# A change to a kernel

A Trainium2 kernel in Tile. Each change is traced through the code before it is run; then its result is given, and at the end why.

## The inputs

From the reference program:

~~~python
kernel_name = 'mk_gnn_preln_d2_gnn_r8_45eb65'
~~~

The reference program's inputs, by name, type and shape:

~~~text
x: float32 [12500, 64]
src: int32 [200000]
dst: int32 [200000]
edge_attr_64: float32 [200000, 64]
L0_gnn_W1l: float32 [64, 64]
L0_gnn_W1r: float32 [64, 64]
L0_gnn_b1: float32 [64]
L0_gnn_W2l: float32 [64, 64]
L0_gnn_W2r: float32 [64, 64]
L0_gnn_b2: float32 [64]
L1_gnn_W1: float32 [192, 64]
L1_gnn_b1: float32 [64]
L1_gnn_W2: float32 [64, 64]
L1_gnn_b2: float32 [64]
~~~

## The kernel

This version passes the check below. Parts that the changes do not touch are left out, as marked.

~~~python
from contextlib import ExitStack
from itertools import chain, zip_longest
import concourse.bass as bass
import concourse.tile as tile
from concourse import mybir
from concourse._compat import with_exitstack
from concourse.masks import make_identity
FT = mybir.dt.float32
BF = mybir.dt.bfloat16
I32 = mybir.dt.int32
AF = mybir.ActivationFunctionType
OP = mybir.AluOpType
AX = mybir.AxisListType
P = 128
def find_blocks(tc, work, psum, begin_i, bad, dst, nb, blk, win):
    nc = tc.nc
    E = dst.shape[0]
    R = 80
    C = E // R
    F = 500
    d = work.tile([R, C], I32, name="find_d")
    nc.sync.dma_start(d, dst.rearrange("(r c) -> r c", c=C))
    n = work.tile([R, 2], I32, name="find_n")
# ... lines 24 to 28 left out
    down = work.tile([R, C], BF, name="find_down")
# ... lines 30 to 32 left out
    flags = work.tile([R, 1], FT, name="find_flags")
    nc.vector.tensor_reduce(flags, down, AX.X, OP.max)
    yield
    q = work.tile([R, C], I32, name="find_q")
    nc.vector.tensor_scalar(q, d, blk.bit_length() - 1, None, op0=OP.arith_shift_right)
    yield
    qb = work.tile([R, C], BF, name="find_qb")
    nc.vector.tensor_copy(qb, q)
    yield
    ids_i = work.tile([R, nb], I32, name="find_ids_i")
    nc.gpsimd.iota(ids_i, pattern=[[1, nb]], base=0, channel_multiplier=0)
    ids = work.tile([R, nb], FT, name="find_ids")
    nc.vector.tensor_copy(ids, ids_i)
    own_i = work.tile([R, 1], I32, name="find_own_i")
    nc.gpsimd.iota(own_i, pattern=[[0, 1]], base=0, channel_multiplier=1)
    own = work.tile([R, 1], FT, name="find_own")
    nc.vector.tensor_copy(own, own_i)
    first = work.tile([R, 1], FT, name="find_first")
    nc.vector.tensor_copy(first, q[:, 0:1])
    less = work.tile([R, nb], FT, name="find_less")
    nc.vector.tensor_scalar(less, ids, first, None, op0=OP.is_gt)
    ones = work.tile([R, R], FT, name="find_ones")
    nc.vector.memset(ones, 1.0)
    pn = psum.tile([R, nb], FT, name="find_pn")
    nc.tensor.matmul(pn, ones, less, start=True, stop=True)
    yield
    pick = work.tile([R, nb], BF, name="find_pick")
    nc.vector.tensor_scalar(pick, pn, -1.0, own, op0=OP.add, op1=OP.is_equal)
    pm = psum.tile([nb, 1], FT, name="find_pm")
    nc.tensor.matmul(pm, less, ones[:, 0:1], start=True, stop=True)
    row = work.tile([nb, C], FT, name="find_row")
    for k in range(0, C, F):
        yield
        pr = psum.tile([nb, F], FT, name="find_pr", bufs=2)
# ... lines 67 to 69 left out
    s = work.tile([nb, 3], FT, name="find_s")
# ... lines 71 to 74 left out
    ident = work.tile([P, P], FT, name="find_ident")
    make_identity(nc, ident)
    pt = psum.tile([1, P], FT, name="find_pt")
# ... lines 78 to 80 left out
    line = work.tile([1, nb + 1], FT, name="find_line")
    nc.vector.tensor_scalar(line[:, 0:nb], pt[:, 0:nb], 0.0, None, op0=OP.max)
    nc.vector.memset(line[:, nb:], float(E))
    begin = work.tile([1, nb], FT, name="find_begin")
    nc.vector.tensor_scalar(begin, line[:, 0:nb], float(E - win), None, op0=OP.min)
    nc.vector.tensor_copy(begin_i, begin)
    many = work.tile([1, nb], FT, name="find_many")
# ... lines 88 to 90 left out
    pf = psum.tile([1, P], FT, name="find_pf")
    nc.tensor.transpose(pf[:, :R], flags, ident[:R, :R])
    yield
    f = work.tile([1, 1], FT, name="find_f")
# ... lines 95 to 115 left out
):
    nc = tc.nc
    N, D = x.shape
    E = src.shape[0]
    BLK = 2 * P
    NB = -(-N // BLK)
    NP = NB * BLK
    FULL = N // BLK
    REST = N - FULL * BLK
    CH = 7
    assert NB % CH == 0 and REST % 2 == 0
    D3 = 3 * D
    W3 = D3 + 1
    T = 34
    TG = T // 2
    WIN = P * T
    S = P
    BIG = 1024.0
    J = 4
    BJ = -(-NB // J)
    TABLES = (*range(1, J), 0)
    order = [B for j in TABLES for B in range(j, NB, J)]
    place = {B: f for f, B in enumerate(order)}
    EROWS = S * NB * BJ
    G = 4
    G3 = 4
    PART = 16
    consts = ctx.enter_context(tc.tile_pool(name="consts", bufs=1))
    dram = ctx.enter_context(tc.tile_pool(name="dram", bufs=1, space=bass.MemoryType.DRAM))
    begin_i = consts.tile([1, NB], I32, name="begin_i")
    bad = consts.tile([1, 1], FT, name="bad")
    first = ExitStack()
    first_in = first.enter_context(tc.tile_pool(name="first_in", bufs=1))
    xs_all = [first_in.tile([P, CH, 2, D], FT, name=f"xs{s}") for s in range(NB // CH)]
# ... lines 150 to 157 left out
    find_work = first.enter_context(tc.tile_pool(name="find", bufs=1))
    find_psum = first.enter_context(tc.tile_pool(name="find_ps", bufs=1, space=bass.MemoryType.PSUM))
# ... lines 160 to 162 left out
    ZW = per // NB
    zero = consts.tile([P, ZW], FT, name="zero")
    nc.gpsimd.memset(zero, 0.0)
    ident = consts.tile([P, P], FT, name="ident")
    make_identity(nc, ident)
    ident_b = consts.tile([P, P], BF, name="ident_b")
    nc.vector.tensor_copy(ident_b, ident)
    local = consts.tile([P, 2, P, 2], BF, name="local")
    nid = consts.tile([P, 2], FT, name="nid")
    with tc.tile_pool(name="ints", bufs=1) as ints:
        local_i = ints.tile([P, 2, P, 2], I32, name="local_i")
        nc.gpsimd.iota(local_i, pattern=[[1, 2], [2, P], [0, 2]], base=1, channel_multiplier=0)
        nc.vector.tensor_copy(local, local_i)
        nid_i = ints.tile([P, 2], I32, name="nid_i")
# ... lines 177 to 179 left out
    wsr = consts.tile([P, 2, 2, D], FT, name="wsr")
    we = consts.tile([P, 2, D], FT, name="we")
    wo = consts.tile([P, 2, D], FT, name="wo")
# ... lines 183 to 185 left out
    with tc.tile_pool(name="raw", bufs=1) as raws, \
            tc.tile_pool(name="raw_ps", bufs=1, space=bass.MemoryType.PSUM) as raw_ps:
        for n, (l, r) in enumerate(((w1l, w1r), (w2l, w2r))):
            raw = raws.tile([D, 2, D], FT, name=f"wraw{n}")
            nc.scalar.dma_start(raw[:, 0], l)
            nc.scalar.dma_start(raw[:, 1], r)
            p = raw_ps.tile([P, D], FT, name="pW", bufs=2)
            nc.tensor.transpose(p, raw.rearrange("o a d -> o (a d)"), ident[:D, :D])
            w = consts.tile([P, D], FT, name=f"wcat{n}")
            nc.vector.tensor_copy(w, p)
            wcat.append(w)
    for n, h in enumerate((slice(0, D), slice(D, P))):
        nc.scalar.dma_start(wsr[h, n, 0], lw1[0:D])
        nc.scalar.dma_start(wsr[h, n, 1], lw1[D:2 * D])
        nc.scalar.dma_start(we[h, n], lw1[2 * D:3 * D])
        nc.scalar.dma_start(wo[h, n], lw2)
    for n, b in enumerate((b1, b2, lb1, lb2)):
        t = consts.tile([P, D], FT, name=f"bias{n}")
        nc.scalar.dma_start(t, b.partition_broadcast(P))
        bias.append(t)
    terms = [dram.tile([EROWS, D], FT, name=f"terms{j}") for j in range(J)]
    srow_b = dram.tile([NB, NB * S], BF, name="srow_b")
    srow_k = dram.tile([NB, NB * S], BF, name="srow_k")
    drow_k = dram.tile([NB, NB * S], BF, name="drow_k")
    x2_mem = dram.tile([NP, D], FT, name="x2_mem")
    b_mem = dram.tile([NP, D3], BF, name="b_mem")
    def zeros():
        n = 2
        for k in range(0, NB, n):
            m = min(n, NB - k)
            for j in range(J):
                nc.sync.dma_start(terms[j].rearrange("(p n r) d -> p n (r d)", p=P, n=NB)[:, k:k + m],
                                  zero.unsqueeze(1).to_broadcast([P, m, ZW]))
                yield
    clearing = zeros()
    ta = consts.tile([P, NB, 2, D3], BF, name="ta")
    CELLS = NB * NB
    scol = consts.tile([P, CELLS + 1], BF, name="scol")
    dcol = consts.tile([P, CELLS + 1], BF, name="dcol")
    nc.vector.memset(scol[:, CELLS:], 0.0)
    nc.vector.memset(dcol[:, CELLS:], 0.0)
    RB = 7
    rcnt = consts.tile([P, NB, 2], FT, name="rcnt")
    def of_block(ap, B):
        return ap[B * BLK:(B + 1) * BLK].rearrange("(p h) d -> p h d", h=2)
    def node_rows(ap, B, sb):
        if B < FULL:
            return of_block(ap, B), sb
        return ap[FULL * BLK:N].rearrange("(p h) d -> p h d", h=2), sb[:REST // 2]
    def bc(ap, n):
        return ap.unsqueeze(len(ap.shape)).to_broadcast([*ap.shape, n])
    def rows(b, n):
        return b.unsqueeze(1).to_broadcast([P, n, D])
    def layernorm_relu(work, o, v, n):
        st = work.tile([P, 3, n], FT, name=f"ln_st{n}")
        nc.vector.tensor_reduce(st[:, 0], v, AX.X, OP.add)
        nc.vector.tensor_scalar(st[:, 0], st[:, 0], 1.0 / D, None, op0=OP.mult)
        xc = work.tile([P, n, D], FT, name=f"ln_xc{n}")
        nc.vector.tensor_sub(xc, v, bc(st[:, 0], D))
        yield
        sq = work.tile([P, n, D], FT, name=f"ln_sq{n}")
        nc.scalar.activation(sq, xc, AF.Square)
        yield
        nc.vector.tensor_reduce(st[:, 1], sq, AX.X, OP.add)
        nc.vector.tensor_scalar(st[:, 1], st[:, 1], 1.0 / D, 1e-5, op0=OP.mult, op1=OP.add)
        yield
        nc.scalar.activation(st[:, 2], st[:, 1], AF.Sqrt)
        yield
        nc.vector.reciprocal(st[:, 1], st[:, 2])
        nc.vector.tensor_mul(sq, xc, bc(st[:, 1], D))
        yield
        nc.scalar.activation(o, sq, AF.Relu)
    def three(work, o, v, sub):
        n = v.shape[1]
        r = work.tile([P, n, D], FT, name=f"three_r{n}", bufs=3)
        nc.scalar.copy(o[:, :, 0:D], v)
        yield
        sub(r, v, o[:, :, 0:D])
        yield
        nc.scalar.copy(o[:, :, D:2 * D], r)
        yield
        sub(o[:, :, 2 * D:], r, o[:, :, D:2 * D])
    def edge_terms(work, psum):
        loads = []
        for q in (*range(BJ - 3), BJ - 1, BJ - 3, BJ - 2):
            blocks = range(q * J, min(q * J + J, NB))
            step = 3 if len(blocks) == J else 4
            loads += [(blocks, t0, min(step, TG - t0)) for t0 in range(0, TG, step)]
        def load(blocks, t0, m):
            n = len(blocks)
            e = work.tile([P, J, 3, 2 * D], FT, name="edges")
            ev = e.rearrange("p j c d -> p (j c) d").rearrange("p (a c) d -> p a c d", a=n if n == J else 1)
            for i, B in enumerate(blocks):
                s = nc.sync.value_load(begin_i[0:1, B:B + 1], min_val=0, max_val=E - WIN)
                a = edge[bass.ds(s, WIN)].rearrange("(p t) d -> p t d", t=T)
                nc.sync.dma_start(ev[:, i, 0:m].rearrange("p c d -> p (c d)"),
                                  a[:, 2 * t0:2 * (t0 + m)].rearrange("p t d -> p (t d)"))
            return ev
        ahead = load(*loads[0])
        for at, (blocks, t0, m) in enumerate(loads):
            n = len(blocks)
            ev = ahead
            if n == J:
                units = [[(i, t0 + c, ev[:, i, c]) for i in range(n)] for c in range(m)]
            else:
                units = [[(0, t0 + c, ev[:, 0, c]) for c in range(m)]]
            for u, unit in enumerate(units):
                k = len(unit)
                pt = psum.tile([P, 4, P], FT, name="pX", bufs=2)
                for c, (_, _, a) in enumerate(unit):
                    nc.tensor.transpose(pt[:, c], a, ident)
                et = work.tile([P, 4, P], FT, name="edges_t")
                nc.scalar.copy(et[:, :k], pt[:, :k])
                if u == 0 and at + 1 < len(loads):
                    ahead = load(*loads[at + 1])
                yield
                pm = psum.tile([P, 4, 2, D], FT, name="pX", bufs=2)
                for c in range(k):
                    nc.tensor.matmul(pm[:, c], et[:, c], we, start=True, stop=True)
                yield
                o = work.tile([P, 4, 2, D], FT, name="terms_o", bufs=4)
                nc.scalar.copy(o[:, :k], pm[:, :k])
                for h in range(2):
                    for c, (i, tg, _) in enumerate(unit):
                        B = blocks[i]
                        t = 2 * tg + h
                        nc.gpsimd.indirect_dma_start(
                            out=terms[B % J][:], out_offset=bass.IndirectOffsetOnAxis(
                                ap=pos[:, B, t:t + 1], axis=0),
                            in_=o[:, c, h], in_offset=None,
                            bounds_check=EROWS - 1, oob_is_err=False)
                        if c % 2 == 1:
                            yield
    class Beside:
        def __init__(self, steps, pace):
            self.steps, self.pace, self.due = steps, pace, 0.0
        def passed(self, us):
            self.due += us
            while self.due >= self.pace and self.steps is not None:
                self.due -= self.pace
                if next(self.steps, self) is self:
                    self.steps = None
        def rest(self):
            while self.steps is not None:
                self.passed(self.pace)
    class Line:
        def __init__(self):
            self.all = []
        def tick(self, new=None):
            if new is not None:
                self.all.append(new)
            self.all = [g for g in self.all if next(g, self) is not self]
        def finish(self):
            while self.all:
                self.tick()
    def features():
        def some(work, s):
            h = work.tile([P, 2 * CH, D], FT, name="h1", bufs=3)
            yield from layernorm_relu(work, h, xs_all[s].rearrange("p b h d -> p (b h) d"), 2 * CH)
            yield from three(work, ta[:, s * CH:(s + 1) * CH].rearrange("p b h d -> p (b h) d"), h,
                             nc.gpsimd.tensor_sub)
        with tc.tile_pool(name="in", bufs=3) as work:
            line = Line()
            for s in range(NB // CH):
                line.tick(some(work, s))
                next(finding, None)
                next(clearing, None)
                line.tick()
                next(finding, None)
                next(clearing, None)
            while line.all:
                line.tick()
                next(finding, None)
                next(clearing, None)
            for _ in finding:
                pass
    features()
    first.close()
    psum_x = ctx.enter_context(tc.tile_pool(name="psum_x", bufs=1, space=bass.MemoryType.PSUM))
    terms_in = ExitStack()
    terms_work = terms_in.enter_context(tc.tile_pool(name="terms", bufs=2, side="right"))
    pos = terms_work.tile([P, NB, T], I32, name="pos", bufs=1)
    beside = Beside(edge_terms(terms_work, psum_x), 10.4 / 6)
    def cells():
        work = stage.enter_context(tc.tile_pool(name="cells", bufs=2))
        psum = stage.enter_context(tc.tile_pool(name="cells_ps", bufs=1, space=bass.MemoryType.PSUM))
        def made(name, shape, dtype, pattern, base, mul):
            i = made_in.tile(shape, I32, name=f"{name}_i")
            nc.gpsimd.iota(i, pattern=pattern, base=base, channel_multiplier=mul)
            o = work.tile(shape, dtype, name=name, bufs=1)
            nc.vector.tensor_copy(o, i)
            return o
        with tc.tile_pool(name="made", bufs=1, side="right") as made_in:
# ... lines 379 to 383 left out
        own = work.tile([P, NB, 2], BF, name="own", bufs=1)
        nc.vector.tensor_scalar(own, diag, 0.0, None, op0=OP.is_equal)
        lead = work.tile([P, P], BF, name="lead", bufs=1)
# ... lines 387 to 389 left out
        ones = work.tile([P, P], BF, name="ones", bufs=1)
        nc.vector.memset(ones, 1.0)
        before = [work.tile([NB, T + 2], BF, name=f"before{n}", bufs=1) for n in range(2)]
        for b in before:
            nc.vector.memset(b, 0.0)
        flat_ones = work.tile([NB, T], FT, name="flat_ones", bufs=1)
        nc.vector.memset(flat_ones, 1.0)
        kv = work.tile([P, NB, T], BF, name="kv", bufs=1)
        slo = work.tile([P, NB, T], BF, name="slo", bufs=1)
        dlo = work.tile([P, NB, T], BF, name="dlo", bufs=1)
        rank = work.tile([P, NB, T], FT, name="rank", bufs=1)
        def edges_in(B0):
            B1 = B0 + CH
            i = work.tile([P, 2, CH, T], I32, name="ids_i")
            for B in range(B0, B1):
                s = nc.sync.value_load(begin_i[0:1, B:B + 1], min_val=0, max_val=E - WIN)
                for n, ap in enumerate((src, dst)):
                    nc.sync.dma_start(i[:, n, B - B0], ap[bass.ds(s, WIN)].rearrange("(p t) -> p t", t=T))
            yield
            yield
            f = work.tile([P, 2, CH, T], FT, name="ids_f")
            nc.vector.tensor_sub(f[:, 0], i[:, 1], off[:, B0:B1].to_broadcast([P, CH, T]))
            nc.vector.tensor_copy(dlo[:, B0:B1], f[:, 0])
            nc.vector.tensor_scalar(f[:, 1], f[:, 0], 0.5, None, op0=OP.is_gt)
            nc.vector.scalar_tensor_tensor(f[:, 1], f[:, 0], BLK + 0.5, f[:, 1], op0=OP.is_lt, op1=OP.mult)
            hi = work.tile([P, CH, T], I32, name="ids_hi")
# ... lines 416 to 419 left out
        def pairs(a):
            return a.rearrange("p (g c) -> p g c", c=2)
        def mid(a, n):
            return a.unsqueeze(2).to_broadcast([a.shape[0], a.shape[1], n, 2])
        def lead_(a, n):
            return a.unsqueeze(1).to_broadcast([a.shape[0], n, a.shape[1], 2])
        def flat(a):
            return a.rearrange("p g k c -> p g (k c)")
        def sort(B):
            v = work.tile([P, TG, 3, NB, 2], BF, name="hot3", bufs=4)
# ... lines 430 to 432 left out
            many = psum.tile([NB, T], FT, name="pH")
# ... lines 434 to 440 left out
            w = work.tile([NB, TG, NB, 2], BF, name="wide")
            nc.vector.tensor_mul(w, mid(pairs(b[:, 0:T]), NB), lead_(own[:NB], TG))
            sums = []
            for g0 in range(0, TG, 5):
                g1 = min(g0 + 5, TG)
                p = psum.tile([P, 5, NB, 2], FT, name="pR", bufs=4)
# ... lines 447 to 454 left out
            r = work.tile([P, T], BF, name="rank_b")
            nc.vector.tensor_scalar(r, rank[:, B], BIG, None, op0=OP.add)
            hot = work.tile([P, TG, S, 2], BF, name="hot_r")
            nc.vector.tensor_tensor(hot, mid(pairs(r), S), lead_(rexp, TG), op=OP.is_equal)
            q = work.tile([P, T], FT, name="pos_f")
# ... lines 460 to 463 left out
            p = psum.tile([P, S], FT, name="pC")
            for g in range(TG):
                for c in range(2):
                    nc.tensor.matmul(p[:2 * NB], v[:, g, 1:3, :, c].rearrange("p v k -> p (v k)"), hot[:, g, :, c],
                                     start=g + c == 0, stop=g + c == TG)
            o = work.tile([2 * NB, S], BF, name="rows_o", bufs=3)
            nc.scalar.copy(o, p[:2 * NB])
            f = place[B]
            nc.sync.dma_start(srow_b[B].rearrange("(k s) -> k s", s=S), o[0:NB])
# ... lines 473 to 475 left out
            pt = psum.tile([P, 2, NB], BF, name="pC")
            nc.tensor.transpose(pt.rearrange("p v k -> p (v k)"), o, ident_b[:2 * NB, :2 * NB])
            nc.scalar.copy(scol[:, 0:CELLS].rearrange("p (k f) -> p k f", f=NB)[:, :, f], pt[:, 0])
            nc.scalar.copy(dcol[:, B * NB:(B + 1) * NB], pt[:, 1])
        for _ in edges_in(0):
            pass
        for _ in range(2):
            next(clearing, None)
        stages, coming = [], iter(())
        CLEAR = 18
        for B in range(NB + 5):
            if B % CH == 3 and B + 4 < NB:
                coming = edges_in(B + 4)
            next(coming, None)
            if B < NB:
                stages.append(sort(B))
            if B == CLEAR:
                for _ in clearing:
                    pass
            for age in (4, 3, 0, 2, 1):
                if 0 <= B - age < NB:
                    next(stages[B - age], None)
                next(clearing, None)
                if B >= CLEAR:
                    beside.passed(12.0 / 5)
        over = work.tile([P, NB, T], BF, name="over", bufs=1)
        nc.vector.tensor_scalar(over, rank, S - BIG - 0.5, None, op0=OP.is_gt)
        nc.vector.scalar_tensor_tensor(over, rank, -0.5, over, op0=OP.is_lt, op1=OP.mult)
        most = work.tile([P, 2], FT, name="most", bufs=1)
        nc.vector.tensor_reduce(most[:, 0:1], over.rearrange("p b t -> p (b t)"), AX.X, OP.max)
        p = psum.tile([P, S], FT, name="pC")
        nc.tensor.transpose(p[0:1], most[:, 0:1], ident)
        nc.vector.tensor_reduce(most[0:1, 1:2], p[0:1], AX.X, OP.max)
        nc.vector.tensor_max(bad, bad, most[0:1, 1:2])
    with ExitStack() as stage:
        cells()
    later_on = ctx.enter_context(tc.tile_pool(name="later_on", bufs=1))
    tb = later_on.tile([P, NB, 2, D3], BF, name="tb")
    def wait_rows(work, name, mem, c0, c1):
        t = work.tile([P, PART * S], BF, name=name)
        flat = mem.rearrange("a b -> (a b)")
        nc.sync.dma_start(t[:, :(c1 - c0) * S], flat[c0 * S:c1 * S].partition_broadcast(P))
        return t
    def turned(work, name, r, n):
        o = work.tile([P, 2, PART * S], BF, name=name)
        def steps():
            for h in range(2):
                nc.vector.tensor_scalar(o[:, h, :n * S], r[:, :n * S], nid[:, h:h + 1], None, op0=OP.is_equal)
                yield
        return o, steps()
    def hot(work, cols, bufs, g=G):
        o = work.tile([P, g // 2, 2 * P, 2], BF, name="hot", bufs=bufs)
        n = cols.shape[1] // 2
        nc.vector.tensor_tensor(
            o[:, :n],
            cols.rearrange("p (g c) -> p g c", c=2).unsqueeze(2).to_broadcast([P, n, 2 * P, 2]),
            local.rearrange("p h q c -> p (h q) c").unsqueeze(1).to_broadcast([P, n, 2 * P, 2]),
            op=OP.is_equal)
        return o
    class Sums:
        def __init__(self, psum):
            self.psum, self.acc = psum, {}
        def add(self, o, r, a, z):
            done = None
            for i in range(a, z):
                c, (B, k) = i - a, divmod(i, NB)
                if k == 0:
                    self.acc[B] = self.psum.tile([P, 2, 2 * P], FT, name="acc")
                for h in range(2):
                    nc.tensor.matmul(self.acc[B][:, h, :W3], o[:, c // 2, h * P:(h + 1) * P, c % 2],
                                     r[:, c, 0:W3], start=k + h == 0, stop=k == NB - 1 and h == 1,
                                     skip_group_check=True)
                if k == NB - 1:
                    done = B
            return done
    turn = [0]
    def rows_with_one(pool):
        made = [pool.tile([P, G, W3 + 1], BF, name=f"rows{n}", bufs=1) for n in range(RB)]
        for r in made:
            nc.vector.memset(r[:, :, D3:], 1.0)
        def next_rows():
            turn[0] += 1
            return made[turn[0] % RB]
        return next_rows
    def parts(g):
        for c0 in range(0, CELLS, PART):
            c1 = min(c0 + PART, CELLS)
            yield c0, c1, [(a, min(a + g, c1)) for a in range(c0, c1, g)]
    def even(a, z):
        return slice(a, z + (z - a) % 2)
    psum = ctx.enter_context(tc.tile_pool(name="sums_ps", bufs=2, space=bass.MemoryType.PSUM))
    sums = Sums(psum)
    layers = ExitStack()
    work = layers.enter_context(tc.tile_pool(name="layers", bufs=2))
    next_rows = rows_with_one(work)
    line = Line()
    def conv(layer, table, w, b, finish, B, acc):
        v = work.tile([P, 2, W3], FT, name="sums")
        nc.scalar.copy(v, acc[:, :, :W3])
        yield
        m = work.tile([P, 2, 2, D], FT, name="both")
        t = table[:, B]
        nc.vector.tensor_add(m[:, :, 1], t[:, :, 0:D], t[:, :, D:2 * D])
        nc.vector.tensor_add(m[:, :, 1], m[:, :, 1], t[:, :, 2 * D:])
        nc.vector.tensor_add(m[:, :, 0], v[:, :, 0:D], v[:, :, D:2 * D])
        nc.vector.tensor_add(m[:, :, 0], m[:, :, 0], v[:, :, 2 * D:D3])
        if layer == 0:
            c = work.tile([P, 2], FT, name="cnt")
            nc.vector.tensor_scalar(c, v[:, :, D3], 1.0, None, op0=OP.max)
            nc.vector.reciprocal(rcnt[:, B], c)
        nc.vector.tensor_mul(m[:, :, 0], m[:, :, 0], bc(rcnt[:, B], D))
        yield
        pt = psum_x.tile([P, 4, P], FT, name="pX", bufs=2)
        for h in range(2):
            nc.tensor.transpose(pt[:, h], m[:, h].rearrange("p a d -> p (a d)"), ident)
        ct = work.tile([P, 2, P], FT, name="both_t")
        nc.scalar.copy(ct, pt[:, :2])
        yield
        po = psum_x.tile([P, 8, D], FT, name="pX", bufs=2)
        for h in range(2):
            nc.tensor.matmul(po[:, h], ct[:, h], w, start=True, stop=True)
        o = work.tile([P, 2, D], FT, name="conv")
        nc.vector.tensor_add(o, po[:, :2], rows(b, 2))
        yield
        yield from finish(B, o)
    def after_conv1(B, o):
        g = work.tile([P, 2, D], FT, name="g", bufs=3)
        nc.scalar.activation(g, o, AF.Relu)
        yield from three(work, tb[:, B], g, nc.vector.tensor_sub)
    def after_conv2(B, o):
        v = work.tile([P, 2, D], FT, name="x2", bufs=3)
# ... lines 607 to 613 left out
        h = work.tile([P, 2, D], FT, name="h2")
# ... lines 615 to 617 left out
        pt = psum_x.tile([P, 4, P], FT, name="pX", bufs=2)
        nc.tensor.transpose(pt[:, 0], h.rearrange("p h d -> p (h d)"), ident)
        ht = work.tile([P, P], FT, name="h2_t")
        nc.scalar.copy(ht, pt[:, 0])
        yield
        po = psum_x.tile([P, 4, P], FT, name="pX", bufs=2)
        nc.tensor.matmul(po[:, 0:2], ht, wsr, start=True, stop=True)
        ab = work.tile([P, 2, 2, D], FT, name="ab", bufs=3)
        nc.scalar.copy(ab[:, 0], po[:, 0:2, :D])
        nc.vector.tensor_add(ab[:, 1], po[:, 0:2, D:], rows(bias[2], 2))
        yield
        last = B >= NB - 2
        b = tb[:, B] if last else work.tile([P, 2, D3], BF, name="b_out", bufs=3)
        for _ in zip_longest(three(work, ta[:, B], ab[:, 0], nc.vector.tensor_sub),
                             three(work, b, ab[:, 1], nc.vector.tensor_sub)):
            yield
        yield
        if not last:
            nc.sync.dma_start(of_block(b_mem, B), b)
    def some_cells(layer, t, c0, a, z):
        n = z - a
        table = (ta, tb)[layer]
        p = psum.tile([P, 2, 512], FT, name="got")
        for c in range(n):
            for h in range(2):
                nc.tensor.matmul(p[:, c // 2, c % 2 * D3:(c % 2 + 1) * D3],
                                 t[:, h, (a - c0 + c) * S:(a - c0 + c + 1) * S],
                                 table[:, (a + c) % NB, h], start=h == 0, stop=h == 1,
                                 skip_group_check=True)
        o = hot(work, dcol[:, even(a, z)], 4)
        g = next_rows()
        if n == G:
            nc.scalar.copy(g[:, :, :D3].rearrange("p (a c) d -> p a c d", c=2),
                           p[:, :, :2 * D3].rearrange("p a (c d) -> p a c d", c=2))
        else:
            for c in range(n):
                nc.scalar.copy(g[:, c, :D3], p[:, c // 2, c % 2 * D3:(c % 2 + 1) * D3])
        yield
        yield
        B = sums.add(o, g, a, z)
        if B is not None:
            yield from conv(layer, table, wcat[layer], bias[layer],
                            (after_conv1, after_conv2)[layer], B, sums.acc[B])
    def ahead(todo, load, turn):
        loaded = [load(p) for p in todo[:2]]
        made = {0: turn(todo[0], loaded[0])}
        for _ in made[0][1]:
            pass
        for i, p in enumerate(todo):
            if i + 2 < len(todo):
                loaded.append(load(todo[i + 2]))
            if i + 1 < len(todo):
                made[i + 1] = turn(todo[i + 1], loaded[i + 1])
            yield p, made[i][0], made[i + 1][1] if i + 1 < len(todo) else iter(())
            if i + 1 < len(todo):
                for _ in made[i + 1][1]:
                    pass
    again = [(s, min(s + CH, NB - 2)) for s in range(0, NB - 2, CH)]
    todo = [(layer, *p) for layer in range(2) for p in parts(G)]
    for (layer, c0, c1, part), t, coming in ahead(
            todo, lambda p: wait_rows(work, "srow", srow_b, p[1], p[2]),
            lambda p, r: turned(work, "turned", r, p[2] - p[1])):
        for a, z in part:
            line.tick(some_cells(layer, t, c0, a, z))
            next(coming, None)
            beside.passed((z - a) * (0.37, 0.375)[layer])
            while layer and again and z - (CELLS - NB) >= again[0][1]:
                B0, B1 = again.pop(0)
                nc.sync.dma_start(tb[:, B0:B1],
                                  b_mem[B0 * BLK:B1 * BLK].rearrange("(b p h) d -> p b h d", p=P, h=2))
# ... lines 688 to 691 left out
    work = ctx.enter_context(tc.tile_pool(name="last", bufs=2))
    def final(K, acc):
        v = work.tile([P, 2, W3], FT, name="sums")
        nc.scalar.copy(v, acc[:, :, :W3])
        xv = work.tile([P, 2, D], FT, name="x2")
        nc.sync.dma_start(xv, of_block(x2_mem, K))
        yield
        c = work.tile([P, 3, 2], FT, name="cnt")
        nc.vector.tensor_scalar(c[:, 0], v[:, :, D3], 1.0, None, op0=OP.max)
        nc.vector.reciprocal(c[:, 1], c[:, 0])
        nc.vector.tensor_scalar(c[:, 2], v[:, :, D3], 1.0, None, op0=OP.min)
        m = work.tile([P, 2, D], FT, name="mean")
        nc.vector.tensor_add(m, v[:, :, 0:D], v[:, :, D:2 * D])
        nc.vector.tensor_add(m, m, v[:, :, 2 * D:D3])
        nc.vector.tensor_mul(m, m, bc(c[:, 1], D))
        o = work.tile([P, 2, D], FT, name="conv")
# ... lines 708 to 710 left out
        pt = psum_x.tile([P, 4, P], FT, name="pX", bufs=2)
        nc.tensor.transpose(pt[:, 0], m.rearrange("p h d -> p (h d)"), ident)
        mt = work.tile([P, P], FT, name="m_t")
        nc.scalar.copy(mt, pt[:, 0])
        yield
        po = psum_x.tile([P, 8, D], FT, name="pX", bufs=2)
        nc.tensor.matmul(po[:, 0:2], mt, wo, start=True, stop=True)
        yield
        nc.vector.tensor_add(o, o, po[:, 0:2])
        yield
        yield
        a, t = node_rows(out, K, o)
        nc.sync.dma_start(a, t)
    hbuf = [work.tile([P, G3, W3 + 1], FT, name=f"hidden{n}", bufs=1) for n in range(6)]
    for t in hbuf:
        nc.vector.memset(t[:, :, D3:], 1.0)
    def upper(t):
        return t.bitcast(BF).rearrange("p g (w c) -> p g w c", c=2)[:, :, :, 1]
    def messages(e, p, ts, td, c0, a, z):
        n = z - a
        for c in range(n):
            K, f = divmod(a + c, NB)
            B = order[f]
            at = slice((a - c0 + c) * S, (a - c0 + c + 1) * S)
            for i, (lt, rt) in enumerate(((ts[:, 0, at], ta[:, K, 0]), (ts[:, 1, at], ta[:, K, 1]),
                                          (td[:, 0, at], tb[:, B, 0]), (td[:, 1, at], tb[:, B, 1]))):
                nc.tensor.matmul(p[:, c], lt, rt[:, 0:2 * D], start=i == 0, stop=False, skip_group_check=True)
                nc.tensor.matmul(p[:, c, 0:D], lt, rt[:, 2 * D:], start=False, stop=i == 3, skip_group_check=True)
        yield
        y = work.tile([P, G3, D], FT, name="y", bufs=4)
        for K in range(a // NB, (z - 1) // NB + 1):
            i, j = max(a, K * NB), min(z, K * NB + NB)
            nc.vector.tensor_add(y[:, i - a:j - a], p[:, i - a:j - a, 0:D], e[K][:, i - K * NB:j - K * NB])
        nc.vector.tensor_add(y[:, :n], p[:, :n, D:], y[:, :n])
        yield
        turn[0] += 1
        w = hbuf[turn[0] % len(hbuf)]
        nc.scalar.activation(w[:, :n, 0:D], y[:, :n], AF.Relu)
        yield
        for i in range(2):
            j = slice(i * D, i * D + D)
            nc.gpsimd.tensor_sub(w[:, :n, (i + 1) * D:(i + 2) * D], w[:, :n, j], upper(w)[:, :n, j])
        o = hot(work, scol[:, even(a, z)], 4, G3)
        yield
        yield
        K = sums.add(o, upper(w), a, z)
        if K is not None:
            yield from final(K, sums.acc[K])
    line = Line()
    e = {}
    def edges_of(p):
        c0, c1 = p[0], p[1]
        for K in range((c0 + NB - 1) // NB, (c1 - 1) // NB + 1):
            e[K] = work.tile([P, NB, D], FT, name="terms_in")
            f = 0
            for j in TABLES:
                n = len(range(j, NB, J))
                nc.sync.dma_start(
                    e[K][:, f:f + n].rearrange("p b d -> p (b d)"),
                    terms[j].rearrange("(s k b) d -> s k (b d)", k=NB, b=BJ)[:, K, 0:n * D])
                f += n
    def turned_both(p, r):
        edges_of(p)
        n = p[1] - p[0]
        ts, s = turned(work, "turned", r[0], n)
        td, d = turned(work, "turned_d", r[1], n)
        return (ts, td), chain(s, d)
    for (c0, c1, part), (ts, td), coming in ahead(
            list(parts(G3)), lambda p: (wait_rows(work, "srow", srow_k, p[0], p[1]),
                                        wait_rows(work, "drow", drow_k, p[0], p[1])), turned_both):
        for n, (a, z) in enumerate(part):
            if n % 2 == 0:
                pair = psum.tile([P, 2, 512], FT, name="got")
            p = pair[:, n % 2].rearrange("p (c d) -> p c d", c=G)
            line.tick(messages(e, p, ts, td, c0, a, z))
            for _ in range(1):
                next(coming, None)
    line.finish()
    bad_out = dram.tile([1, 1], I32, name="bad_out")
    bad_i = consts.tile([1, 1], I32, name="bad_i")
# ... lines 791 to 793 left out
def general_path(tc, x, src, dst, edge, w1l, w1r, b1, w2l, w2r, b2, lw1, lb1, lw2, lb2, out):
    nc = tc.nc
    N, D = x.shape
    E = src.shape[0]
    Q = 125
    EC, NC = E // Q, N // Q
    assert EC * Q == E and NC * Q == N
    SP_ROWS = N + P
    W = D + 1
    with ExitStack() as ctx:
        keep = ctx.enter_context(tc.tile_pool(name="g_keep", bufs=1))
        work = ctx.enter_context(tc.tile_pool(name="g_work", bufs=1))
        dram = ctx.enter_context(tc.tile_pool(name="g_dram", bufs=1, space=bass.MemoryType.DRAM))
        psum = ctx.enter_context(tc.tile_pool(name="g_psum", bufs=1, space=bass.MemoryType.PSUM))
        ident = keep.tile([P, P], FT, name="g_ident")
        make_identity(nc, ident)
        before_i = keep.tile([P, P], I32, name="g_before_i")
        nc.gpsimd.iota(before_i, pattern=[[-1, P]], base=0, channel_multiplier=1)
        before = keep.tile([P, P], FT, name="g_before")
        nc.vector.tensor_scalar(before, before_i, 0, None, op0=OP.is_gt)
        spare_i = keep.tile([P, 1], I32, name="g_spare_i")
        nc.gpsimd.iota(spare_i, pattern=[[0, 1]], base=N, channel_multiplier=1)
        spare = keep.tile([P, 1], FT, name="g_spare")
        nc.vector.tensor_copy(spare, spare_i)
        ids = {}
        for name, ap in (("src", src), ("dst", dst)):
            t = keep.tile([Q, EC], I32, name=f"g_{name}")
            nc.sync.dma_start(t, ap.rearrange("(q c) -> q c", c=EC))
            ids[name] = t
        ones = keep.tile([Q, 1], FT, name="g_ones")
        nc.vector.memset(ones, 1.0)
        zeros = keep.tile([Q, W], FT, name="g_zeros")
        nc.vector.memset(zeros, 0.0)
        def transposed(o, a):
            m = a.shape[0]
            p = psum.tile([P, P], FT, name="g_pt")
            nc.tensor.transpose(p[:D, :m], a, ident[:m, :m])
            nc.vector.tensor_copy(o, p[:D, :m])
        weights = []
        for n, w in enumerate((w1l, w1r, w2l, w2r)):
            raw = work.tile([D, D], FT, name="g_raw")
            nc.sync.dma_start(raw, w)
            t = keep.tile([D, D], FT, name=f"g_w{n}")
            transposed(t, raw)
            weights.append(t)
        for n, w in enumerate((lw1[0:D], lw1[D:2 * D], lw1[2 * D:3 * D], lw2)):
            t = keep.tile([D, D], FT, name=f"g_lw{n}")
# ... lines 841 to 844 left out
        for n, b in enumerate((b1, b2, lb1, lb2)):
            t = keep.tile([Q, D], FT, name=f"g_bias{n}")
            nc.sync.dma_start(t, b.partition_broadcast(Q))
            bias.append(t)
        tab = {k: dram.tile([N, D], FT, name=f"g_{k}") for k in ("h", "g", "x2", "a", "b")}
        sums = [dram.tile([SP_ROWS, W], FT, name=f"g_sum{k}") for k in range(3)]
        def rows(ap, i):
            return ap.rearrange("(c q) d -> c q d", q=Q)[bass.ds(i, 1)].rearrange("c q d -> (c q) d")
        def load(ap, i, name):
            t = work.tile([Q, ap.shape[1]], FT, name=name)
            nc.sync.dma_start(t, rows(ap, i))
            return t
        def times(pairs):
            turned = []
            for k, (a, _) in enumerate(pairs):
                t = work.tile([D, Q], FT, name=f"g_turned{k}")
                transposed(t, a)
                turned.append(t)
            p = psum.tile([Q, D], FT, name="g_pm")
            for k, (_, w) in enumerate(pairs):
                nc.tensor.matmul(p, turned[k], w, start=k == 0, stop=k == len(pairs) - 1)
            return p
        def layernorm_relu(o, v):
            st = work.tile([Q, 3], FT, name="g_st")
            xc = work.tile([Q, D], FT, name="g_xc")
            sq = work.tile([Q, D], FT, name="g_sq")
            nc.vector.tensor_reduce(st[:, 0:1], v, AX.X, OP.add)
            nc.vector.tensor_scalar(st[:, 0:1], st[:, 0:1], 1.0 / D, None, op0=OP.mult)
            nc.vector.tensor_scalar(xc, v, st[:, 0:1], None, op0=OP.subtract)
            nc.vector.tensor_mul(sq, xc, xc)
            nc.vector.tensor_reduce(st[:, 1:2], sq, AX.X, OP.add)
            nc.vector.tensor_scalar(st[:, 1:2], st[:, 1:2], 1.0 / D, 1e-5, op0=OP.mult, op1=OP.add)
            nc.scalar.activation(st[:, 2:3], st[:, 1:2], AF.Sqrt)
            nc.vector.reciprocal(st[:, 1:2], st[:, 2:3])
            nc.vector.tensor_scalar(o, xc, st[:, 1:2], 0.0, op0=OP.mult, op1=OP.max)
        def column(name, c, dtype):
            t = work.tile([Q, 1], dtype, name=f"g_{name}_{dtype.name if hasattr(dtype, 'name') else str(dtype)[-3:]}")
            nc.vector.tensor_copy(t, ids[name][:, bass.ds(c, 1)])
            return t
        def take(table, idx, name):
            t = work.tile([Q, D], FT, name=name)
            nc.gpsimd.indirect_dma_start(
                out=t[:, :], out_offset=None, in_=table[:],
                in_offset=bass.IndirectOffsetOnAxis(ap=idx[:, :], axis=0))
            return t
        def add_rows(table, key, c, r):
            f = column(key, c, FT)
            pi = psum.tile([Q, Q], FT, name="g_pi")
            nc.tensor.transpose(pi, f.to_broadcast([Q, Q]), ident[:Q, :Q])
            sel = work.tile([Q, Q], FT, name="g_sel")
            nc.vector.tensor_scalar(sel, pi, f, None, op0=OP.is_equal)
            m = work.tile([Q, Q], FT, name="g_selm")
            nc.vector.tensor_mul(m, sel, before[:Q, :Q])
            st = work.tile([Q, 2], FT, name="g_adds")
# ... lines 899 to 902 left out
            idx = work.tile([Q, 1], I32, name="g_addi")
            nc.vector.tensor_copy(idx, st[:, 1:2])
            pa = psum.tile([Q, W], FT, name="g_pa")
            nc.tensor.matmul(pa, sel, r, start=True, stop=True)
            pay = work.tile([Q, W], FT, name="g_pay")
# ... lines 908 to 911 left out
        with tc.For_i(0, NC, 1) as i:
            v = load(x, i, "g_v")
            h = work.tile([Q, D], FT, name="g_h_t")
# ... lines 915 to 921 left out
        def sage(table, total, w_l, w_r, b, finish):
            with tc.For_i(0, EC, 1) as c:
                r = work.tile([Q, W], FT, name="g_r")
# ... lines 925 to 928 left out
            with tc.For_i(0, NC, 1) as i:
                v = load(total[0:N], i, "g_total")
                h = load(table, i, "g_v")
                k = work.tile([Q, 2], FT, name="g_cnt")
                nc.vector.tensor_scalar(k[:, 0:1], v[:, D:], 1.0, None, op0=OP.max)
                nc.vector.reciprocal(k[:, 1:2], k[:, 0:1])
                m = work.tile([Q, D], FT, name="g_mean")
                nc.vector.tensor_scalar(m, v[:, :D], k[:, 1:2], None, op0=OP.mult)
                p = times(((m, w_l), (h, w_r)))
                o = work.tile([Q, D], FT, name="g_conv")
                nc.vector.tensor_add(o, p, b)
                finish(i, o)
        def first(i, o):
            g = work.tile([Q, D], FT, name="g_h_t")
            nc.scalar.activation(g, o, AF.Relu)
            nc.sync.dma_start(rows(tab["g"], i), g)
        def second(i, o):
# ... lines 946 to 948 left out
            h = work.tile([Q, D], FT, name="g_h_t")
            layernorm_relu(h, v)
            for k, w in (("a", ws), ("b", wd)):
                p = times(((h, w),))
                t = work.tile([Q, D], FT, name="g_out_t")
# ... lines 954 to 960 left out
        with tc.For_i(0, EC, 1) as c:
            e = work.tile([Q, D], FT, name="g_edge")
# ... lines 963 to 968 left out
            r = work.tile([Q, W], FT, name="g_r")
# ... lines 970 to 972 left out
        with tc.For_i(0, NC, 1) as i:
            v = load(sums[2][0:N], i, "g_total")
            x2 = load(tab["x2"], i, "g_v")
            k = work.tile([Q, 3], FT, name="g_cnt")
# ... lines 977 to 979 left out
            m = work.tile([Q, D], FT, name="g_mean")
            nc.vector.tensor_scalar(m, v[:, :D], k[:, 1:2], None, op0=OP.mult)
            p = times(((m, wo),))
            o = work.tile([Q, D], FT, name="g_conv")
# ... lines 984 to 987 left out
def kernel_body(tc, *args):
    with tc.manual_schedule():
        bad = fast_path(tc, *args)
    nc = tc.nc
    with tc.tile_pool(name="which", bufs=1) as pool:
        t = pool.tile([1, 1], I32, name="bad_t")
        nc.sync.dma_start(t, bad)
        again = nc.values_load(t[0:1, 0:1], min_val=0, max_val=1)
    with tc.If(again != 0):
        general_path(tc, *args)
_INS = ['x', 'src', 'dst', 'edge_attr_64', 'L0_gnn_W1l', 'L0_gnn_W1r', 'L0_gnn_b1', 'L0_gnn_W2l',
        'L0_gnn_W2r', 'L0_gnn_b2', 'L1_gnn_W1', 'L1_gnn_b1', 'L1_gnn_W2', 'L1_gnn_b2']
_OUTS = [((12500, 64), 'float32')]
def kernel(**inputs):
# ... lines 1002 to 1008 left out
    for name in _INS:
        a = _np.ascontiguousarray(inputs[name])
        arrays[f"in_{name}_dram"] = a
        args.append(nc.dram_tensor(f"in_{name}_dram", a.shape, _mybir.dt.from_np(a.dtype), kind="ExternalInput").ap())
    for i, (shape, dtype) in enumerate(_OUTS):
        dt = _mybir.dt.from_np(_np.dtype(dtype))
        args.append(nc.dram_tensor(f"out_{i}_dram", shape, dt, kind="ExternalOutput").ap())
# ... lines 1016 to 1018 left out
    got = tuple(r.results[0][f"out_{i}_dram"] for i in range(len(_OUTS)))
    return got[0]
~~~

## The check

Each version is built for the chip and then run in the instruction-level simulator with its race detector on. The run must end, and the outputs must be finite and agree with the reference within bounds. A version can fail by a data race, a semaphore race, a deadlock, NaN or inf, wrong values, a read of memory that it has not written, or a refusal by the build. The simulator fills memory that was never written with NaN and refuses most reads of bytes that still belong to an earlier tile. Tile gives a tile its slot at its first write; tiles of one tag take their slots in the order in which the code first writes them, while other ready work may be reordered; a deadlock over slots is found when the kernel is built.

## Change 1, to the kernel above

~~~diff
--- before.py
+++ after.py
@@ -281,6 +281,19 @@
                 nc.sync.dma_start(ev[:, i, 0:m].rearrange("p c d -> p (c d)"),
                                   a[:, 2 * t0:2 * (t0 + m)].rearrange("p t d -> p (t d)"))
             return ev
+        def scatter(o, blocks, unit):
+            for h in range(2):
+                for c, (i, tg, _) in enumerate(unit):
+                    B = blocks[i]
+                    t = 2 * tg + h
+                    nc.gpsimd.indirect_dma_start(
+                        out=terms[B % J][:], out_offset=bass.IndirectOffsetOnAxis(
+                            ap=pos[:, B, t:t + 1], axis=0),
+                        in_=o[:, c, h], in_offset=None,
+                        bounds_check=EROWS - 1, oob_is_err=False)
+                    if c % 2 == 1:
+                        yield
+        before = iter(())
         ahead = load(*loads[0])
         for at, (blocks, t0, m) in enumerate(loads):
             n = len(blocks)
@@ -294,28 +307,30 @@
                 pt = psum.tile([P, 4, P], FT, name="pX", bufs=2)
                 for c, (_, _, a) in enumerate(unit):
                     nc.tensor.transpose(pt[:, c], a, ident)
+                if u == 0 and at + 1 < len(loads):
+                    ahead = load(*loads[at + 1])
+                yield
                 et = work.tile([P, 4, P], FT, name="edges_t")
                 nc.scalar.copy(et[:, :k], pt[:, :k])
-                if u == 0 and at + 1 < len(loads):
-                    ahead = load(*loads[at + 1])
+                next(before, None)
+                yield
+                next(before, None)
                 yield
                 pm = psum.tile([P, 4, 2, D], FT, name="pX", bufs=2)
                 for c in range(k):
                     nc.tensor.matmul(pm[:, c], et[:, c], we, start=True, stop=True)
+                next(before, None)
                 yield
+                next(before, None)
+                yield
+                for _ in before:
+                    pass
                 o = work.tile([P, 4, 2, D], FT, name="terms_o", bufs=4)
                 nc.scalar.copy(o[:, :k], pm[:, :k])
-                for h in range(2):
-                    for c, (i, tg, _) in enumerate(unit):
-                        B = blocks[i]
-                        t = 2 * tg + h
-                        nc.gpsimd.indirect_dma_start(
-                            out=terms[B % J][:], out_offset=bass.IndirectOffsetOnAxis(
-                                ap=pos[:, B, t:t + 1], axis=0),
-                            in_=o[:, c, h], in_offset=None,
-                            bounds_check=EROWS - 1, oob_is_err=False)
-                        if c % 2 == 1:
-                            yield
+                before = scatter(o, blocks, unit)
+                yield
+        for _ in before:
+            pass
     class Beside:
         def __init__(self, steps, pace):
             self.steps, self.pace, self.due = steps, pace, 0.0
@@ -570,6 +585,7 @@
     next_rows = rows_with_one(work)
     line = Line()
     def conv(layer, table, w, b, finish, B, acc):
+        yield
         v = work.tile([P, 2, W3], FT, name="sums")
         nc.scalar.copy(v, acc[:, :, :W3])
         yield
@@ -588,12 +604,14 @@
         pt = psum_x.tile([P, 4, P], FT, name="pX", bufs=2)
         for h in range(2):
             nc.tensor.transpose(pt[:, h], m[:, h].rearrange("p a d -> p (a d)"), ident)
+        yield
         ct = work.tile([P, 2, P], FT, name="both_t")
         nc.scalar.copy(ct, pt[:, :2])
         yield
         po = psum_x.tile([P, 8, D], FT, name="pX", bufs=2)
         for h in range(2):
             nc.tensor.matmul(po[:, h], ct[:, h], w, start=True, stop=True)
+        yield
         o = work.tile([P, 2, D], FT, name="conv")
         nc.vector.tensor_add(o, po[:, :2], rows(b, 2))
         yield
@@ -617,16 +635,18 @@
         nc.sync.dma_start(of_block(x2_mem, B), v)
         pt = psum_x.tile([P, 4, P], FT, name="pX", bufs=2)
         nc.tensor.transpose(pt[:, 0], h.rearrange("p h d -> p (h d)"), ident)
+        yield
         ht = work.tile([P, P], FT, name="h2_t")
         nc.scalar.copy(ht, pt[:, 0])
         yield
         po = psum_x.tile([P, 4, P], FT, name="pX", bufs=2)
         nc.tensor.matmul(po[:, 0:2], ht, wsr, start=True, stop=True)
+        yield
         ab = work.tile([P, 2, 2, D], FT, name="ab", bufs=3)
         nc.scalar.copy(ab[:, 0], po[:, 0:2, :D])
         nc.vector.tensor_add(ab[:, 1], po[:, 0:2, D:], rows(bias[2], 2))
         yield
-        last = B >= NB - 2
+        last = B >= NB - 3
         b = tb[:, B] if last else work.tile([P, 2, D3], BF, name="b_out", bufs=3)
         for _ in zip_longest(three(work, ta[:, B], ab[:, 0], nc.vector.tensor_sub),
                              three(work, b, ab[:, 1], nc.vector.tensor_sub)):
@@ -637,21 +657,19 @@
     def some_cells(layer, t, c0, a, z):
         n = z - a
         table = (ta, tb)[layer]
-        p = psum.tile([P, 2, 512], FT, name="got")
-        for c in range(n):
-            for h in range(2):
-                nc.tensor.matmul(p[:, c // 2, c % 2 * D3:(c % 2 + 1) * D3],
-                                 t[:, h, (a - c0 + c) * S:(a - c0 + c + 1) * S],
-                                 table[:, (a + c) % NB, h], start=h == 0, stop=h == 1,
-                                 skip_group_check=True)
-        o = hot(work, dcol[:, even(a, z)], 4)
         g = next_rows()
-        if n == G:
-            nc.scalar.copy(g[:, :, :D3].rearrange("p (a c) d -> p a c d", c=2),
-                           p[:, :, :2 * D3].rearrange("p a (c d) -> p a c d", c=2))
-        else:
-            for c in range(n):
-                nc.scalar.copy(g[:, c, :D3], p[:, c // 2, c % 2 * D3:(c % 2 + 1) * D3])
+        for c in range(0, n, 2):
+            m = min(2, n - c)
+            p = psum.tile([P, 512], FT, name="got", bufs=4)
+            for i in range(c, c + m):
+                for h in range(2):
+                    nc.tensor.matmul(p[:, (i - c) * D3:(i - c + 1) * D3],
+                                     t[:, h, (a - c0 + i) * S:(a - c0 + i + 1) * S],
+                                     table[:, (a + i) % NB, h], start=h == 0, stop=h == 1,
+                                     skip_group_check=True)
+            nc.scalar.copy(g[:, c:c + m, :D3], p[:, :m * D3].rearrange("p (c d) -> p c d", c=m))
+        o = hot(work, dcol[:, even(a, z)], 5)
+        yield
         yield
         yield
         B = sums.add(o, g, a, z)
@@ -672,7 +690,7 @@
             if i + 1 < len(todo):
                 for _ in made[i + 1][1]:
                     pass
-    again = [(s, min(s + CH, NB - 2)) for s in range(0, NB - 2, CH)]
+    again = [(s, min(s + CH, NB - 3)) for s in range(0, NB - 3, CH)]
     todo = [(layer, *p) for layer in range(2) for p in parts(G)]
     for (layer, c0, c1, part), t, coming in ahead(
             todo, lambda p: wait_rows(work, "srow", srow_b, p[1], p[2]),
@@ -778,10 +796,8 @@
     for (c0, c1, part), (ts, td), coming in ahead(
             list(parts(G3)), lambda p: (wait_rows(work, "srow", srow_k, p[0], p[1]),
                                         wait_rows(work, "drow", drow_k, p[0], p[1])), turned_both):
-        for n, (a, z) in enumerate(part):
-            if n % 2 == 0:
-                pair = psum.tile([P, 2, 512], FT, name="got")
-            p = pair[:, n % 2].rearrange("p (c d) -> p c d", c=G)
+        for a, z in part:
+            p = psum.tile([P, 512], FT, name="got", bufs=4).rearrange("p (c d) -> p c d", c=G)
             line.tick(messages(e, p, ts, td, c0, a, z))
             for _ in range(1):
                 next(coming, None)
~~~

### Trace

1. The diff, hunk by hunk.
- `edge_terms`: the scatter loop becomes generator `scatter(o, blocks, unit)`. It is drained one unit later through `before`. The copies out of `pt` and `pm` (tag `pX`, 2 slots) move one and two steps later.
- `conv`: a `yield` at the head, one between the transposes and `ct`, and one between the `po` matmuls and `conv`.
- `after_conv2`: a `yield` after the transpose and one after the `wsr` matmul. `last` becomes `B >= NB - 3`.
- `some_cells`: `got` becomes `[P, 512]` with `bufs=4`, one per two cells. `hot` takes 5 buffers, and there is a third `yield` before `sums.add`.
- `again`: the bound is `NB - 3`.
- Last stage: `got` is one `[P, 512]` tile per call instead of half a pair.

2. Constants: N = 12500, so NB = 49, CELLS = 2401, D3 = 192, W3 = 193, TG = 17. PSUM holds `pX` 2 × 2 KiB, `acc` `[P, 2, 256]` fp32 2 × 2 KiB, and `got` 4 × 2 KiB. That is 8 banks, as before (`got` was 2 × 2 banks). SBUF grows by one `hot` buffer, 2 KiB per partition, replacing nothing else. The growth is small.

3. Are the new `got` writes right? For n = 4: c = 0 and 2, m = 2, columns 0:192 and 192:384 of one bank. Each cell's h = 0 matmul starts and h = 1 adds. The second cell's start clears the bank's bits but not its data, as the Trainium skill's PSUM page says, and the first cell's group has finished by then. The copy `p[:, :m * D3]` takes 384 columns into `g[:, c:c + 2, :D3]`. For the last cell, n = 1, m = 1, 192 columns are written and read. `even(a, z)` reaches column 2401 of `dcol`, which `nc.vector.memset(dcol[:, CELLS:], 0.0)` fills. No fault here.

4. In the last stage, `p` has 512 columns seen as (4, 128). `messages` writes `p[:, c]` for c < n and reads `:n` only. One bank per tile, groups in sequence: clean.

5. Do the rotated buffers still hold? `rows` has RB = 7, and a tile taken at tick τ is read at τ+3, so 4 are in use. `hot` has 4 live against 5. `terms_o`: unit u's tile is drained by `for _ in before: pass` before the tile of u+1 is written, and 4 buffers cover it. The generator receives `o`, `blocks`, `unit` as arguments, so late evaluation does not rebind them. The trailing `for _ in before` emits the last unit's scatters. In `edge_terms`, `ahead` is replaced inside u = 0, but `units` was built from the old `ev`. With 2 `edges` slots this stays as it was.

6. Does `acc` survive the extra tick? Block B's sums end at t0 and `v` is copied at t0+1. Block B+1 takes the second slot, and B+2 comes about 24 ticks later. Closed.

7. Can three `pX` tiles be open at once? Conv writes at t0+3 (read at +4) and at t0+5 (read at +6). `after_conv2` lines 607 to 613 and 615 to 617 are left out; call their own yields H, beside the five of `layernorm_relu`. Then its transpose comes at t0+12+H and its matmul at t0+14+H. The next block's conv starts 12 or 13 ticks later, so its writes fall at t0+15/17 or t0+16/18. For H from 1 to 6 two convs hold a tile across one tick. `edge_terms` may hold a third, since `pm` stays open for two steps. The blocked transpose would precede a new `some_cells` whose `got` matmuls feed a ScalarE copy, ahead of the copy that frees the slot. If the engines kept strictly the written order, this closes a cycle. The stated rule lets other ready work be reordered, and the `got` matmuls are ready. What `manual_schedule` forbids is not printed, so this stays a possible deadlock, not a proved one.

8. Does `last = B >= NB - 3` keep the layer-1 table intact? For B = 46, `b = tb[:, B]` is now written directly by `three(work, b, ab[:, 1], ...)`. In layer 1 the same `tb` is the source: `table[:, (a + i) % NB, h]`. The last reader of `tb[:, 46]` is the cell of block 48 with k = 46, index 48·49+46 = 2398. Cells go four to a tick, so it is issued at tick 599.

9. When is block 46's write issued? Its last cell is 46·49+48 = 2302, tick 575. Three yields give `sums.add` at tick 578 = t0. Conv: bare yield at t0, `v` +1, `m` +2, transposes +3, `ct` +4, `po` +5, `conv` +6, `after_conv2` entered at +7. The five layernorm yields and H put the transpose at +12+H, `ht` +13+H, the `wsr` matmul +14+H, `ab` +15+H, and the first write of `b` at +16+H. That is tick 594+H. `Line.tick` runs older generators first, so a write at tick 599 also precedes the new cells' read. The read sees the old table only if H is 6 or more.

10. Checking the passing code with the same count: block 47's last cell is 2351, tick 587, t0 = 589, write at +11+H = 600+H, after tick 599. The old bound NB - 2 is safe even with H = 0. Block 46 written directly would have come at 588+H, so it went through `b_out` and `b_mem`. Its DMA came at 592+H, before the reload at tick 599, which bounds H by 7. The added yields gain six ticks for block 46, while moving it to the direct path needs twelve less H.

11. How large can H be? Ten lines are left out. They must include forming `v`, the layernorm call and the `x2_mem` store (the last is shown by the diff). Six plain yields among the rest is unlikely, though not excluded. For smaller H, cell (48, 46) multiplies by block 46's projected rows for the edge network instead of its layer-1 features. Tile's dependencies order write before read as issued, so there is no race and every value is finite.

12. The reload: `again` ends with (42, 46), taken at z = 2400. Block 45's DMA comes at tick 586+H, before it. Blocks 46 to 48 are not reloaded, which agrees with `last`.

13. Weighing: space, banks, `got`, `hot` and scatter order close. The early overwrite of `tb[:, 46]` follows from printed counts unless six yields are hidden. The slot cycle on `pX` would be met earlier, at the build, but hangs on how strictly the order is kept. The forecast is finite but wrong rows for destination nodes of block 48 that have sources in block 46, with a slot deadlock as the second possibility.

Verdict before the run: it gives wrong values (chance of passing: 22 in 100).

### Result

The version deadlocked.

~~~text
DeadlockException: Deadlock detected!
Tile pX_29577 (needed by I-29578, InstMatmult from kernel.py::606) is waiting for a slot of tag 'pX' (without tag= or offset=, a tile's tag is its name) of pool 'psum_x' (bufs=2); all of that tag's slots are held by pX_29528, pX_29575.
Tile hot_29670 (needed by I-29671, InstTensorTensor from kernel.py::544) is waiting for a slot of tag 'hot' (without tag= or offset=, a tile's tag is its name) of pool 'layers' (bufs=5); all of that tag's slots are held by hot_29464, hot_29493, hot_29525, hot_29600, hot_29634.
Tile srow_29773 (needed by I-29774, InstDMACopy from kernel.py::532) is waiting for a slot of tag 'srow' (without tag= or offset=, a tile's tag is its name) of pool 'layers' (bufs=2); all of that tag's slots are held by srow_29466, srow_29642.
If the tiles on a line above must be live at the same time, raise bufs= for their tag or give some of them another tag.
  line 1032, in kernel: with _tile.TileContext(nc) as tc:
~~~

## Trying a fix

Step 7 found it: line 606 is `conv`'s transpose needing `pX_29577`. `pX_29575`, one instruction earlier, is likely `after_conv2`'s and `pX_29528` `edge_terms`'s; four new yields postpone evacuation. The `hot` and `srow` waits follow. Removing those yields suits two slots. Steps 8 and 9 require restoring both `NB - 2` bounds.

~~~diff
--- before.py
+++ after.py
@@ -605,5 +605,4 @@
         for h in range(2):
             nc.tensor.transpose(pt[:, h], m[:, h].rearrange("p a d -> p (a d)"), ident)
-        yield
         ct = work.tile([P, 2, P], FT, name="both_t")
         nc.scalar.copy(ct, pt[:, :2])
@@ -612,5 +611,4 @@
         for h in range(2):
             nc.tensor.matmul(po[:, h], ct[:, h], w, start=True, stop=True)
-        yield
         o = work.tile([P, 2, D], FT, name="conv")
         nc.vector.tensor_add(o, po[:, :2], rows(b, 2))
@@ -636,5 +634,4 @@
         pt = psum_x.tile([P, 4, P], FT, name="pX", bufs=2)
         nc.tensor.transpose(pt[:, 0], h.rearrange("p h d -> p (h d)"), ident)
-        yield
         ht = work.tile([P, P], FT, name="h2_t")
         nc.scalar.copy(ht, pt[:, 0])
@@ -642,10 +639,9 @@
         po = psum_x.tile([P, 4, P], FT, name="pX", bufs=2)
         nc.tensor.matmul(po[:, 0:2], ht, wsr, start=True, stop=True)
-        yield
         ab = work.tile([P, 2, 2, D], FT, name="ab", bufs=3)
         nc.scalar.copy(ab[:, 0], po[:, 0:2, :D])
         nc.vector.tensor_add(ab[:, 1], po[:, 0:2, D:], rows(bias[2], 2))
         yield
-        last = B >= NB - 3
+        last = B >= NB - 2
         b = tb[:, B] if last else work.tile([P, 2, D3], BF, name="b_out", bufs=3)
         for _ in zip_longest(three(work, ta[:, B], ab[:, 0], nc.vector.tensor_sub),
@@ -691,5 +687,5 @@
                 for _ in made[i + 1][1]:
                     pass
-    again = [(s, min(s + CH, NB - 3)) for s in range(0, NB - 3, CH)]
+    again = [(s, min(s + CH, NB - 2)) for s in range(0, NB - 2, CH)]
     todo = [(layer, *p) for layer in range(2) for p in parts(G)]
     for (layer, c0, c1, part), t, coming in ahead(
~~~

Only `edge_terms` now holds a `pX` tile across a step, leaving one slot free. Block 46 stores to `b_mem` at tick 594+H; H is likely 3 by the message's numbering, and the reload is at 599, so H above 5 would fail. Layer 0's block 48 finishes `tb[:, 48]` at tick 612, one before layer 1 reads it; `conv`'s two removed yields would have made it 614. SBUF space remains a small risk. Chance of passing: 87 in 100.

The patched version passed the check.

The run confirms that the slot deadlock is gone and, off chip, the values pass. The patch cures the fault but gives up four of the added steps and the wider bounds. "Only `edge_terms` now holds a `pX` tile across a step" is false: `final` yields between writing and reading `po`. "Steps 8 and 9 require" overstates: they, and H "likely 3", rest on left-out lines. The tick counts for layer 0's block 48 are one too high: its last write to `tb[:, 48]` comes at tick 611, two before the first read at 613, and the two removed yields would have made it 613. In that tick `Line.tick` still runs the older generator's write before the new read. No run tested the bounds alone.

## Why change 1 failed

The deciding rule is that the written order is kept on each engine; it rests on `with tc.manual_schedule():` and on the message. A tile whose freeing copy is written on ScalarE behind a copy that waits for matmuls written behind the blocked one therefore stays held. The earlier kernel was protected by adjacency: `conv` and `after_conv2` emptied each `pX` tile in the step that wrote it, and of `edge_terms`' tiles only `pm` outlived a step.

On a chip. The build stops while the instructions are being ordered, so no program exists and nothing reaches a chip.

The trace in hindsight. Step 7 reached the cause, then ranked it second with "The stated rule lets other ready work be reordered", though `tile_gnn_preln_kernel` wraps `fast_path` in `with tc.manual_schedule():`. Step 1 also misstates one move: the copy out of `pm` goes only one step later, from one step after its write to two. The trace never counted how long `edge_terms` lasts: six yields a unit at a pace of 10.4 / 6, against about 1.5 per tick, keep it alive through most of layer 1, so a third holder recurs.

Steps 8 to 11 made an early overwrite of `tb[:, 46]` the first failure. The build stopped first, and the patched version restores both `NB - 2` bounds, so it does not test whether the effect would have left the bounds of the check. The ranking was wrong in any case, since a build deadlock comes before any value.

Step 6 also misstates a distance. A block of 49 cells lasts 12 or 13 ticks, so the first sums of block B+2 take an `acc` slot 12 or 13 ticks after t0, not about 24. The copy at t0+1 still comes well before that, so its conclusion about `acc` holds.

To carry over. When a `yield` is put between a PSUM write and its evacuation in generators that share a tag under `manual_schedule`, count the tiles open across all generators at the worst step, and take the written order as kept when looking for a cycle.
